# # Attention readout: half-height low-order context products on two row groups, a second transposed-weights copy, and two pairs of small buffers folded together

A Trainium2 kernel in raw Bass, reviewed for correctness before it was run.

## The reference

~~~python
import numpy as np
import jax
import jax.numpy as jnp
def _softmax(x, axis=-1):
    return jax.nn.softmax(x, axis=axis)
def _gelu(x):
    return jax.nn.gelu(x, approximate=True)
def _silu(x):
    return jax.nn.silu(x)
def _sigmoid(x):
    return jax.nn.sigmoid(x)
def _layernorm(x, axis=-1, eps=1e-05):
    m = jnp.mean(x, axis=axis, keepdims=True)
    v = jnp.var(x, axis=axis, keepdims=True)
    return (x - m) / jnp.sqrt(v + eps)
def _scatter_add(tgt, idx, src, axis=0):
    return tgt.at[idx].add(src)
def _segment_sum(src, seg, n):
    return jax.ops.segment_sum(src, seg, n)
kernel_name = 'mk_xattn_ffn_d1_seqx_r2_228e2e'
def setup_inputs(seed: int=0):
    np.random.seed(seed)
    _w = jnp.asarray
    def _rec_inputs():
        import jax
        import jax.numpy as jnp
        _rk = jax.random.key(seed)
        x = -0.000125 + 0.9999 * jax.random.normal(jax.random.fold_in(_rk, 1), (8, 1024, 1024), jnp.float32)
        _lenS = 1024 - jax.random.randint(jax.random.fold_in(_rk, 7), (8,), 0, max(1, 1024 // 4) + 1, jnp.int32)
        _lenS2 = 64 - jax.random.randint(jax.random.fold_in(_rk, 8), (8,), 0, max(1, 64 // 4) + 1, jnp.int32)
        _ctx_2048P = jax.random.normal(jax.random.fold_in(_rk, 11), (8, 16, 1024), jnp.float32)
        _ctx_2048c = jax.random.dirichlet(jax.random.fold_in(_rk, 511), 0.3 * jnp.ones((16,), jnp.float32), (8, 64))
        _ctx_2048t = jnp.einsum('bsk,bkd->bsd', _ctx_2048c, _ctx_2048P)
        _ctx_2048t = _ctx_2048t * jax.lax.rsqrt(jnp.mean(jnp.square(_ctx_2048t)) + 1e-12) * 0.953939
        ctx_2048 = -0.000514642 + 1.00011 * (_ctx_2048t + 0.3 * jax.random.normal(jax.random.fold_in(_rk, 611), (8, 64, 1024), jnp.float32))
        _validS = jnp.arange(1024)[None, :] < _lenS[:, None]
        _validS2 = jnp.arange(64)[None, :] < _lenS2[:, None]
        _causal = jnp.tril(jnp.ones((1024, 1024), dtype=bool))
        mask_BxS2_bk0 = jnp.logical_not(jnp.broadcast_to(_validS2[:, :], (8, 64)))
        return (x, ctx_2048, mask_BxS2_bk0)
    x, ctx_2048, mask_BxS2_bk0 = _rec_inputs()
    def _L0_xattn_setup():
        import jax, jax.numpy as jnp
        import numpy as np
        key = jax.random.key(seed)
        k1, k2, k3 = jax.random.split(key, 3)
        B, S, D, M = (8, 1024, 1024, 128)
        hidden_states = jax.random.normal(k1, (B, S, D), dtype=jnp.float32)
        memory_tokens = jax.random.normal(k2, (B, M, D), dtype=jnp.float32)
        memory_mask = jax.random.randint(k3, (B, M), 0, 2).astype(jnp.bool_)
        return {'hidden_states': hidden_states, 'memory_tokens': memory_tokens, 'memory_mask': memory_mask}
    _L0_xattn_all = _L0_xattn_setup()
    _L0_xattn_in = {k: v for k, v in _L0_xattn_all.items() if k in ()}
    del _L0_xattn_all
    def _L0_ffn_setup():
        import jax, jax.numpy as jnp
        import numpy as np
        NUM_EXPERTS = 8
        RANK = 16
        TOP_K = 2
        SCALING = 32.0 / RANK
        IN_F = 1024
        OUT_F = 1024
        key = jax.random.key(seed)
        k1, k2, k3, k4, k5 = jax.random.split(key, 5)
        B, T = (4, 1024)
        x = jax.random.normal(k1, (B, T, IN_F), dtype=jnp.float32)
        bound_w = 1.0 / np.sqrt(IN_F)
        weight = jax.random.uniform(k2, (OUT_F, IN_F), jnp.float32, -bound_w, bound_w)
        lora_A = jax.random.uniform(k3, (NUM_EXPERTS, RANK, IN_F), jnp.float32, -bound_w, bound_w)
        lora_B = 0.02 * jax.random.normal(k4, (NUM_EXPERTS, OUT_F, RANK), dtype=jnp.float32)
        router_w = jax.random.uniform(k5, (NUM_EXPERTS, IN_F), jnp.float32, -bound_w, bound_w)
        return {'x': x, 'weight': weight, 'lora_A': lora_A, 'lora_B': lora_B, 'router_w': router_w}
    _L0_ffn_all = _L0_ffn_setup()
    _L0_ffn_in = {k: v for k, v in _L0_ffn_all.items() if k in ('weight', 'lora_A', 'lora_B', 'router_w')}
    del _L0_ffn_all
    return {'x': x, 'ctx_2048': ctx_2048, 'mask_BxS2_bk0': mask_BxS2_bk0, 'L0_ffn_weight': _L0_ffn_in['weight'], 'L0_ffn_lora_A': _L0_ffn_in['lora_A'], 'L0_ffn_lora_B': _L0_ffn_in['lora_B'], 'L0_ffn_router_w': _L0_ffn_in['router_w']}
def reference(x, ctx_2048, mask_BxS2_bk0, L0_ffn_weight, L0_ffn_lora_A, L0_ffn_lora_B, L0_ffn_router_w):
    import jax
    import jax.numpy as jnp
    def _L0_xattn_ref(hidden_states, memory_tokens, memory_mask):
        import jax, jax.numpy as jnp
        import numpy as np
        B, S, D = hidden_states.shape
        scale = 1.0 / jnp.sqrt(jnp.asarray(D, hidden_states.dtype))
        scores = jnp.einsum('bsd,bmd->bsm', hidden_states, memory_tokens) * scale
        neg_inf = jnp.asarray(-1e+30, scores.dtype)
        scores = jnp.where(memory_mask[:, None, :], scores, neg_inf)
        attn = jax.nn.softmax(scores, axis=-1)
        readout = jnp.einsum('bsm,bmd->bsd', attn, memory_tokens)
        valid_b = jnp.any(memory_mask, axis=-1)
        out = jnp.where(valid_b[:, None, None], readout, jnp.zeros_like(readout))
        return out
    def _L0_ffn_ref(x, weight, lora_A, lora_B, router_w):
        import jax, jax.numpy as jnp
        import numpy as np
        NUM_EXPERTS = 8
        RANK = 16
        TOP_K = 2
        SCALING = 32.0 / RANK
        IN_F = 1024
        OUT_F = 1024
        B, T, D = x.shape
        N = B * T
        base = jnp.einsum('btd,od->bto', x, weight)
        logits = jnp.einsum('btd,ed->bte', x, router_w)
        probs = jax.nn.softmax(logits, axis=-1)
        topk_vals, topk_idx = jax.lax.top_k(probs, TOP_K)
        topk_vals = topk_vals / topk_vals.sum(axis=-1, keepdims=True)
        w_dense = jnp.zeros((N, NUM_EXPERTS), dtype=x.dtype).at[jnp.arange(N)[:, None], topk_idx.reshape(N, TOP_K)].set(topk_vals.reshape(N, TOP_K))
        x_flat = x.reshape(N, D)
        Ax = jnp.einsum('nd,erd->ner', x_flat, lora_A)
        expert_out = jnp.einsum('ner,ne,eor->no', Ax, w_dense, lora_B) * SCALING
        return base + expert_out.reshape(B, T, OUT_F)
    x = x + _L0_xattn_ref(_layernorm(x, axis=-1), ctx_2048, mask_BxS2_bk0)
    x = x + _L0_ffn_ref(_layernorm(x, axis=-1), L0_ffn_weight, L0_ffn_lora_A, L0_ffn_lora_B, L0_ffn_router_w)
    return x
_drawn_inputs = setup_inputs
def setup_inputs(seed=0):
    import zlib
    import numpy as np
    out = dict(_drawn_inputs(seed))
    spreads = {}
    factors = {}
    for name, (base, spread) in spreads.items():
        noise = np.random.default_rng([zlib.crc32(name.encode()), seed]).standard_normal(out[name].shape)
        drawn = base * np.exp(spread * noise) if base else spread * noise
        out[name] = jnp.asarray(drawn.astype(out[name].dtype))
    for name, factor in factors.items():
        out[name] = (out[name] * factor).astype(out[name].dtype)
    return out
~~~

## The kernel before

This version passed the check below.

Parts that the change does not touch are left out, as marked.

~~~python
import concourse.bass as bass
from concourse import mybir
from contextlib import ExitStack
def xattn_lora_moe_kernel(
    nc: bass.Bass,
    x_in: bass.AP,
    xT_in: bass.AP,
    ctx_in: bass.AP,
    ctxT_in: bass.AP,
    mask_in: bass.AP,
    wT_in: bass.AP,
    bT_in: bass.AP,
    out: bass.AP,
):
    f32 = mybir.dt.float32
    f32r = mybir.dt.float32r
    u8 = mybir.dt.uint8
    u32 = mybir.dt.uint32
    ALU = mybir.AluOpType
    ACT = mybir.ActivationFunctionType
    AX = mybir.AxisListType
    P = 128
    NT, _, D = x_in.shape
    NB, M, _ = ctx_in.shape
    ER, O = bT_in.shape
    WC = wT_in.shape[2]
    LR = WC - O
    E = LR - ER
    R = ER // E
    C = D // P
    HC = C // 2
    H = 512
    TPB = NT // NB
    T2 = 2 * P
    XS = 4
    Q = 4
    QP = P // Q
    DQ = D // Q
    TS = 2
    QS = Q // TS
    EPS = 1e-5
    SCALING = 2.0
    SCALE = float(D) ** -0.5
    MASKED = 1e30
    assert D == 2 * H and O == 2 * H and M * 2 == P and ER == P and TPB % XS == 0
    SIDE = WC // 6 * 2
    W0 = O - 2 * SIDE
    GROUPS = [(0, W0 + LR), (W0 + LR, SIDE), (W0 + LR + SIDE, SIDE)]
    OUTS = [(0, W0), (W0, SIDE), (W0 + SIDE, SIDE)]
    G = len(GROUPS)
    WPARTS = 4
    CP = C // WPARTS
    def count(tile, per, more=0):
        b, j = tile
        return b * (TPB * per) + (j * per + more)
    def after(tile, n):
        return (tile[0], tile[1] + n)
    def exists(tile):
        return not isinstance(tile[0], int) or tile[0] * TPB + tile[1] < NT
    def slot(tile):
        return tile[1] % XS
    def pairs(tile, per, more=0):
        b, j = tile
        return b * (TPB // 2 * per) + (j // 2 * per + more)
    stack = ExitStack()
    with stack:
        def sb(name, shape, dt=f32):
            return stack.enter_context(nc.sbuf_tensor(name, shape, dt))
        def ps(name, shape):
            return stack.enter_context(nc.psum_tensor(name, shape, f32))
        def sem(name):
            return stack.enter_context(nc.semaphore(name))
        w_hi = sb("w_hi", [P, C, WC], f32r)
        w_lo = sb("w_lo", [P, C, WC], f32r)
        b_hi = sb("b_hi", [P, O], f32r)
        b_lo = sb("b_lo", [P, O], f32r)
        w_raw = [sb(f"w_raw{i}", [P, C, GROUPS[0][1]]) for i in range(2)]
        ctxT = sb("ctxT", [P, C, 2 * M], f32r)
        ctx_hi = sb("ctx_hi", [P, D], f32r)
        ctx_lo = sb("ctx_lo", [P, D], f32r)
        ctx_raw = sb("ctx_raw", [P, D])
        ctxT_raw = sb("ctxT_raw", [P, C, M])
        ctxT_centred = sb("ctxT_centred", [P, C, M])
        ctx_sum = sb("ctx_sum", [P, M])
        mask_raw = sb("mask_raw", [P, M], u8)
        mask_f = sb("mask_f", [P, M])
        mask_bias = sb("mask_bias", [P, M])
        any_valid = sb("any_valid", [P, 1])
        x = sb("x", [P, XS, D])
        b_raw = x[:, XS - 1, :]
        xn = sb("xn", [P, D])
        xq = sb("xq", [P, Q, DQ])
        xT_raw = sb("xT_raw", [P, 2, 2, C, P])
        xT_hi = sb("xT_hi", [P, 2, C, P], f32r)
        xT_lo = sb("xT_lo", [P, 2, C, P], f32r)
        sT = sb("sT", [P, T2])
        x2T = sb("x2T", [P, C, P])
        xT2_hi = sb("xT2_hi", [P, 2, C, P], f32r)
        xT2_lo = sb("xT2_lo", [P, 2, C, P], f32r)
        ident = sb("ident", [P, P])
        one_dth = sb("one_dth", [P, P])
        iota8 = sb("iota8", [P, E])
        neg_half = sb("neg_half", [P, 1])
        eps_sum = sb("eps_sum", [P, 1])
        neg_mean1 = sb("neg_mean1", [P, 1])
        sum_sq1 = sb("sum_sq1", [P, 1])
        var_eps1 = sb("var_eps1", [P, 1])
        rstd1 = sb("rstd1", [P, 1])
        first_stats1 = sb("first_stats1", [P, 12])
        first_mean_var1 = sb("first_mean_var1", [P, 2])
        stats2 = sb("stats2", [P, 12])
        mean_var2 = sb("mean_var2", [P, 2])
        var_eps2 = sb("var_eps2", [P, 1])
        rstd2 = sb("rstd2", [P, 1])
        neg_mean2 = sb("neg_mean2", [P, 1])
        shift2 = sb("shift2", [P, 1])
        s_part = sb("s_part", [P, M])
        s_all = sb("s_all", [P, M])
        neg_max = sb("neg_max", [P, 1])
        e_all = sb("e_all", [P, M])
        e_split = sb("e_split", [P, 2 * M], f32r)
        e_sum = sb("e_sum", [P, 1])
        e_inv = sb("e_inv", [P, 1])
        e_scale = sb("e_scale", [P, 1])
        eT = sb("eT", [P, P], f32r)
        top8 = sb("top8", [P, 8])
        top8_at = sb("top8_at", [P, 8], u32)
        top2_at = sb("top2_at", [P, 2])
        gate_num = sb("gate_num", [P, 1])
        gate_den = sb("gate_den", [P, 1])
        gate_inv = sb("gate_inv", [P, 1])
        gate_b = sb("gate_b", [P, E])
        w_dense = sb("w_dense", [P, E])
        h = sb("h", [P, ER])
        hT_hi = sb("hT_hi", [P, P], f32r)
        hT_lo = sb("hT_lo", [P, P], f32r)
        base_ps = [[ps(f"base_ps{g}_{k}", [P, H]) for k in range(2 if g == 0 else 1)] for g in range(G)]
        s_ps = ps("s_ps", [P, H])
        h_ps = ps("h_ps", [P, H])
        ro_ps = ps("ro_ps", [P, D])
        st_ps = ro_ps[:, 0:2 * M]
        et_ps = ro_ps[:, H:H + P]
        def base_bank(tile, g):
            return base_ps[g][tile[1] % len(base_ps[g])]
        def lr_ps(tile):
            return base_bank(tile, 0)[:, W0:W0 + LR]
        def half(t, i):
            return t[:, i * H:(i + 1) * H]
        def chunks(t, i):
            return t[:, i * HC:(i + 1) * HC, :].rearrange("p c n -> p (c n)")
        def w_columns(t, g):
            c0, n = GROUPS[g]
            return t[:, :, c0:c0 + n]
        def w_part(t, g, r):
            return w_columns(t, g)[:, r * CP:(r + 1) * CP, :]
        def raw_part(g, r):
            return w_raw[g % 2][:, r * CP:(r + 1) * CP, 0:GROUPS[g][1]]
        x_loaded = [sem(f"x_loaded{s}") for s in range(XS)]
        stored = [sem(f"stored{s}") for s in range(XS)]
        xT_loaded = [[sem(f"xT_loaded{k}_{i}") for i in range(2)] for k in range(2)]
        ctxT_loaded = sem("ctxT_loaded")
        ctx_loaded = [sem(f"ctx_loaded{i}") for i in range(3)]
        w_loaded = [[sem(f"w_loaded{g}_{r}") for r in range(WPARTS)] for g in range(G)]
        b_loaded = sem("b_loaded")
        CONSTANTS = E + 4
        constants_ready = sem("constants_ready")
        ident_zeroed = sem("ident_zeroed")
        waits_alone = sem("waits_alone")
        w_hi_done = [sem(f"w_hi_done{g}") for g in range(G)]
        w_split = [[sem(f"w_split{g}_{r}") for r in range(WPARTS)] for g in range(G)]
        b_hi_done = sem("b_hi_done")
        b_split = sem("b_split")
        ctx_sum_done = sem("ctx_sum_done")
        ctx_mean_done = sem("ctx_mean_done")
        ctx_centred = sem("ctx_centred")
        ctxT_hi_done = sem("ctxT_hi_done")
        ctxT_split = sem("ctxT_split")
        ctx_hi_done = sem("ctx_hi_done")
        ctx_split = sem("ctx_split")
        mask_step = sem("mask_step")
        ln1_step = sem("ln1_step")
        var_eps1_done = sem("var_eps1_done")
        rstd1_done = sem("rstd1_done")
        xT_hi_done = sem("xT_hi_done")
        xT_split = sem("xT_split")
        first_sT_done = sem("first_sT_done")
        first_sT_copied = sem("first_sT_copied")
        first_ln1_step = sem("first_ln1_step")
        sT_done = sem("sT_done")
        sT_copied = sem("sT_copied")
        scores_done = sem("scores_done")
        softmax_step = sem("softmax_step")
        exp_done = sem("exp_done")
        e_split_done = sem("e_split_done")
        eT_done = sem("eT_done")
        eT_copied = sem("eT_copied")
        readout_done = sem("readout_done")
        x1_done = sem("x1_done")
        ln2_step = sem("ln2_step")
        rstd2_done = sem("rstd2_done")
        neg_mean2_done = sem("neg_mean2_done")
        shift2_done = sem("shift2_done")
        xn_done = sem("xn_done")
        xq_loaded = sem("xq_loaded")
        x2T_done = sem("x2T_done")
        x2T_hi_done = sem("x2T_hi_done")
        x2T_split = sem("x2T_split")
        lr_done = sem("lr_done")
        router_step = sem("router_step")
        gate_exp_done = sem("gate_exp_done")
        h_done = sem("h_done")
        hT_done = sem("hT_done")
        hT_hi_done = sem("hT_hi_done")
        hT_split = sem("hT_split")
        base_done = sem("base_done")
        FREE = 2 * G
        out_done = sem("out_done")
        block = stack.enter_context(nc.Block())
# ... lines 219 to 292 left out
            pool.wait_ge(ident_zeroed, 1)
            pool.affine_select(out=ident[:, :], in_=ident[:, :], compare_op=ALU.not_equal, fill=1.0,
                               base=0, pattern=[[-1, P]], channel_multiplier=1).then_inc(constants_ready, 1)
            for e in range(E):
                pool.memset(iota8[:, e:e + 1], float(e)).then_inc(constants_ready, 1)
            pool.memset(one_dth[:, :], 1.0 / D).then_inc(constants_ready, 1)
            pool.memset(neg_half[:, :], -0.5).then_inc(constants_ready, 1)
            pool.memset(eps_sum[:, :], EPS * D).then_inc(constants_ready, 1)
            pool.wait_ge(constants_ready, CONSTANTS)
            def norm1(tile):
                pool.wait_ge(ln1_step, count(tile, 2, 2))
                pool.tensor_tensor(var_eps1[:, :], sum_sq1[:, :], eps_sum[:, :], ALU.add).then_inc(var_eps1_done, 1)
                pool.wait_ge(var_eps1_done, count(tile, 1, 1))
                pool.tensor_tensor(rstd1[:, :], var_eps1[:, :], neg_half[:, :], ALU.pow).then_inc(rstd1_done, 1)
            def norm2(tile):
                pool.wait_ge(ln2_step, count(tile, 4, 4))
                pool.tensor_tensor(rstd2[:, :], var_eps2[:, :], neg_half[:, :], ALU.pow).then_inc(rstd2_done, 1)
                pool.wait_ge(neg_mean2_done, count(tile, 1, 1))
                pool.wait_ge(rstd2_done, count(tile, 1, 1))
                pool.tensor_tensor(shift2[:, :], neg_mean2[:, :], rstd2[:, :], ALU.mult).then_inc(shift2_done, 1)
            def step(tile):
                if exists(after(tile, 2)):
                    norm1(after(tile, 2))
                    norm2(after(tile, 2))
            norm1((0, 0))
            pool.wait_ge(softmax_step, 2)
            norm1((0, 1))
            w_low(pool, 0, 0)
            norm2((0, 0))
            w_low(pool, 0, 2)
            w_low(pool, 1, 0)
            w_low(pool, 1, 1)
            norm2((0, 1))
            w_low(pool, 1, 2)
            w_low(pool, 1, 3)
            w_low(pool, 2, 0)
            w_low(pool, 2, 1)
            pool.wait_ge(b_loaded, 16)
            pool.tensor_copy(b_hi[:, :], b_raw).then_inc(b_hi_done, 1)
            for j in range(TPB):
                step((0, j))
            with pool.Fori(1, NB - 1) as b:
                for j in range(TPB):
                    step((b, j))
            for j in range(TPB):
                step((NB - 1, j))
        @block.scalar
        def _(act):
            def ctxT_high(b):
                act.wait_ge(ctx_centred, b + 1)
                act.copy(ctxT[:, :, 0:M], ctxT_centred[:, :, :]).then_inc(ctxT_hi_done, 1)
            def ctx_high(b):
                act.wait_ge(ctx_loaded[0], b * 16 + 16)
                act.wait_ge(ctx_loaded[1], b * 16 + 16)
                act.wait_ge(readout_done, count((b, 0), 2))
                act.copy(ctx_hi[:, :], ctx_raw[:, :]).then_inc(ctx_hi_done, 1)
            def norm1_mean(tile):
                b, j = tile
                xs = x[:, slot(tile), :]
                junk = x2T[:, :, :].rearrange("p c n -> p (c n)")
                act.wait_ge(x_loaded[slot(tile)], b * (16 * TPB // XS) + 16 * (j // XS + 1))
                act.wait_ge(rstd1_done, count(tile, 1))
                if not isinstance(b, int) or b > 0 or j > 1:
                    act.wait_ge(x2T_split, count(tile, 2, -2))
                act.activation(junk, xs, ACT.Identity, scale=-1.0 / D, accum_out=neg_mean1[:, :]).then_inc(ln1_step, 1)
            def norm1_squares(tile):
                xs = x[:, slot(tile), :]
                junk = x2T[:, :, :].rearrange("p c n -> p (c n)")
                act.wait_ge(ln1_step, count(tile, 2, 1))
                act.activation(junk, xs, ACT.Square, bias=neg_mean1[:, :], accum_out=sum_sq1[:, :]).then_inc(ln1_step, 1)
            def xT_high(tile, i):
                b, j = tile
                k = j // 2 % 2
                act.wait_ge(xT_loaded[k][i], b * (16 * TPB // 4) + 16 * (j // 4 + 1))
                act.wait_ge(sT_done, pairs(tile, 1))
                act.copy(xT_hi[:, i], xT_raw[:, k, i]).then_inc(xT_hi_done, 1)
            def sT_copy(tile):
                act.wait_ge(sT_done, pairs(tile, 1, 1))
                act.wait_ge(scores_done, count(tile, 1))
                act.copy(sT[:, :], s_ps[:, 0:T2]).then_inc(sT_copied, 1)
            def softmax_exp(tile):
                act.wait_ge(softmax_step, count(tile, 5, 3))
                act.wait_ge(e_split_done, count(tile, 1))
                act.wait_ge(x1_done, count(tile, 2))
                act.wait_ge(eT_done, count(tile, 1))
                act.activation(e_all[:, :], s_all[:, :], ACT.Exp, bias=neg_max[:, :],
                               accum_out=e_sum[:, :]).then_inc(exp_done, 1)
                act.activation(e_split[:, 0:M], s_all[:, :], ACT.Exp, bias=neg_max[:, :]).then_inc(exp_done, 1)
            def eT_copy(tile):
                act.wait_ge(eT_done, count(tile, 1, 1))
                act.wait_ge(readout_done, count(tile, 2))
                act.copy(eT[:, :], et_ps).then_inc(eT_copied, 1)
            def norm2(tile):
                act.wait_ge(shift2_done, count(tile, 1, 1))
                act.wait_ge(x2T_done, count(tile, TS))
                act.activation(xn[:, :], x[:, slot(tile), :], ACT.Identity, bias=shift2[:, :],
                               scale=rstd2[:, :]).then_inc(xn_done, 1)
            def x2T_high(tile):
                act.wait_ge(x2T_done, count(tile, TS, TS))
                for i in range(2):
                    act.copy(chunks(xT2_hi[:, tile[1] % 2], i), chunks(x2T, i)).then_inc(x2T_hi_done, 1)
            def gate_exp(tile):
                act.wait_ge(router_step, count(tile, 7, 1))
                act.activation(gate_num[:, :], top8[:, 0:1], ACT.Exp, bias=top8[:, 1:2],
                               scale=-1.0).then_inc(gate_exp_done, 1)
            def hT_high(tile):
                act.wait_ge(hT_done, count(tile, 1, 1))
                act.copy(hT_hi[:, :], h_ps[:, 0:P]).then_inc(hT_hi_done, 1)
            def first_sT_copy():
                act.wait_ge(first_sT_done, 1)
                act.copy(sT[:, 0:P], s_ps[:, 0:P]).then_inc(first_sT_copied, 1)
            def second_sT_copy():
                act.wait_ge(sT_done, 1)
                act.copy(sT[:, P:T2], s_ps[:, P:T2]).then_inc(sT_copied, 1)
            def first_norm2():
                act.wait_ge(shift2_done, 1)
                act.activation(xn[:, :].rearrange("p (c a n) -> p a c n", a=Q, n=QP),
                               x[:, 0, :].rearrange("p (a c n) -> p a c n", a=Q, n=QP), ACT.Identity,
                               bias=shift2[:, :], scale=rstd2[:, :]).then_inc(xn_done, 1)
            def first_x2T_high():
                for i in range(2):
                    act.wait_ge(x2T_done, i + 1)
                    act.copy(chunks(xT2_hi[:, 0], i), base_bank((0, 0), 1 + i)[:, :]).then_inc(x2T_hi_done, 1)
            def w_high(g, r):
                act.wait_ge(w_loaded[g][r], 16)
                act.copy(w_part(w_hi, g, r), raw_part(g, r)).then_inc(w_hi_done[g], 1)
            def step(tile):
                b, j = tile
                nxt, nxt2 = after(tile, 1), after(tile, 2)
                if exists(nxt):
                    norm2(nxt)
                if exists(nxt2):
                    norm1_mean(nxt2)
                gate_exp(tile)
                if exists(nxt2):
                    norm1_squares(nxt2)
                if j % 2 == 0 and exists(nxt2):
                    sT_copy(nxt2)
                if j == TPB - 2 and exists((b, TPB)):
                    ctx_high(b + 1)
                if j % 2 == 0 and exists(after(tile, 4)):
                    for i in range(2):
                        xT_high(after(tile, 4), i)
                if exists(nxt2):
                    softmax_exp(nxt2)
                if j == TPB - 3 and exists((b, TPB)):
                    ctxT_high(b + 1)
                hT_high(tile)
                if exists(nxt2):
                    eT_copy(nxt2)
                if exists(nxt):
                    x2T_high(nxt)
            act.dma_start(xT_raw[:, 0, 0], xT_in[0]).then_inc(xT_loaded[0][0], 16)
            act.dma_start(x[:, 1, :], x_in[1]).then_inc(x_loaded[1], 16)
            act.dma_start(xT_raw[:, 0, 1], xT_in[1]).then_inc(xT_loaded[0][1], 16)
            xT_high((0, 0), 0)
            ctxT_high(0)
            norm1_mean((0, 0))
            norm1_squares((0, 0))
            first_sT_copy()
            ctx_high(0)
            softmax_exp((0, 0))
            xT_high((0, 0), 1)
            eT_copy((0, 0))
            for r in range(3):
                w_high(0, r)
            second_sT_copy()
            w_high(0, 3)
            first_norm2()
            softmax_exp((0, 1))
            first_x2T_high()
            eT_copy((0, 1))
            for r in range(WPARTS):
                w_high(1, r)
            for i in range(2):
                xT_high((0, 2), i)
            norm2((0, 1))
            gate_exp((0, 0))
            for r in range(WPARTS):
                w_high(2, r)
            sT_copy((0, 2))
            norm1_mean((0, 2))
            norm1_squares((0, 2))
            softmax_exp((0, 2))
            hT_high((0, 0))
# ... lines 478 to 489 left out
        def _(dve):
            def ctx_low(b):
                dve.wait_ge(ctx_hi_done, b + 1)
                dve.tensor_tensor(ctx_lo[:, :], ctx_raw[:, :], ctx_hi[:, :].bitcast(f32),
                                  ALU.subtract).then_inc(ctx_split, 1)
            def mask(b):
                dve.wait_ge(ctx_loaded[2], b * 16 + 16)
                dve.tensor_copy(mask_f[:, :], mask_raw[:, :]).then_inc(mask_step, 1)
                dve.wait_ge(mask_step, b * 3 + 1)
                dve.tensor_scalar(mask_bias[:, :], mask_f[:, :], -1.0, MASKED, ALU.add, ALU.mult)\
                   .then_inc(mask_step, 1)
                dve.reduce_max(any_valid[:, :], mask_f[:, :], AX.X).then_inc(mask_step, 1)
            def ctx_sum_chunks(b):
                dve.wait_ge(ctxT_loaded, b * 16 + 16)
                dve.tensor_reduce(out=ctx_sum[:, :], in_=ctxT_raw[:, :, :].rearrange("p c m -> p m c"), axis=AX.X,
                                  op=ALU.add).then_inc(ctx_sum_done, 1)
            def ctx_centre(b):
# ... lines 507 to 514 left out
            def first_norm1_stats():
                dve.wait_ge(x_loaded[1], 16)
                for i in range(2):
                    dve.bn_stats(first_stats1[:, 6 * i:6 * i + 6], half(x[:, 1, :], i)).then_inc(first_ln1_step, 1)
                dve.wait_ge(first_ln1_step, 2)
                dve.sem_inc(waits_alone, 1)
# ... lines 521 to 536 left out
            def softmax_scores(tile):
# ... lines 538 to 541 left out
                dve.wait_ge(scores_done, count(tile, 1, 1))
                dve.scalar_tensor_tensor(out=s_part[:, :], in0=st_ps[:, M:2 * M], scalar=rstd1[:, :],
                                         in1=mask_bias[:, :], op0=ALU.mult, op1=ALU.add).then_inc(softmax_step, 1)
                dve.wait_ge(softmax_step, count(tile, 5, 1))
                dve.scalar_tensor_tensor(out=s_all[:, :], in0=st_ps[:, 0:M], scalar=rstd1[:, :],
                                         in1=s_part[:, :], op0=ALU.mult, op1=ALU.add).then_inc(softmax_step, 1)
                dve.wait_ge(softmax_step, count(tile, 5, 2))
                dve.tensor_reduce(out=neg_max[:, :], in_=s_all[:, :], axis=AX.X, op=ALU.max,
                                  negate=True).then_inc(softmax_step, 1)
            def softmax_split(tile):
                dve.wait_ge(exp_done, count(tile, 2, 2))
                dve.tensor_tensor(e_split[:, M:2 * M], e_all[:, :], e_split[:, 0:M].bitcast(f32),
                                  ALU.subtract).then_inc(e_split_done, 1)
                dve.reciprocal(e_inv[:, :], e_sum[:, :]).then_inc(softmax_step, 1)
                dve.wait_ge(softmax_step, count(tile, 5, 4))
                dve.tensor_tensor(e_scale[:, :], e_inv[:, :], any_valid[:, :], ALU.mult).then_inc(softmax_step, 1)
            def add_readout(tile):
                dve.wait_ge(softmax_step, count(tile, 5, 5))
                for i in range(2):
                    xh = half(x[:, slot(tile), :], i)
                    dve.wait_ge(readout_done, count(tile, 2, i + 1))
                    dve.scalar_tensor_tensor(out=xh, in0=half(ro_ps, i), scalar=e_scale[:, :], in1=xh,
                                             op0=ALU.mult, op1=ALU.add).then_inc(x1_done, 1)
            def norm2_stats(tile):
                dve.wait_ge(x1_done, count(tile, 2, 2))
                for i in range(2):
                    dve.bn_stats(stats2[:, 6 * i:6 * i + 6], half(x[:, slot(tile), :], i)).then_inc(ln2_step, 1)
                dve.wait_ge(ln2_step, count(tile, 4, 2))
                dve.sem_inc(waits_alone, 1)
# ... lines 571 to 652 left out
            def add_bases(tile):
                for g in range(G):
                    add_base(tile, g)
            dve.sem_inc(out_done, FREE)
            dve.wait_ge(constants_ready, CONSTANTS)
            ctx_sum_chunks(0)
            ctx_centre(0)
            xT_low((0, 0), 0)
            ctxT_low(0)
            mask(0)
            first_norm1_stats()
            softmax_scores((0, 0))
            ctx_low(0)
            softmax_split((0, 0))
            xT_low((0, 0), 1)
            add_readout((0, 0))
            norm2_stats((0, 0))
            softmax_scores((0, 1))
            w_low(dve, 0, 1)
            softmax_split((0, 1))
            first_x2T_low()
            w_low(dve, 0, 3)
            add_readout((0, 1))
            norm2_stats((0, 1))
            for i in range(2):
                xT_low((0, 2), i)
            router_top((0, 0))
            router_gate((0, 0))
            w_low(dve, 2, 2)
            w_low(dve, 2, 3)
            softmax_scores((0, 2))
            b_low()
            softmax_split((0, 2))
            hT_low((0, 0))
            for i in range(TS):
                x2_transposes((0, 1), i)
            x2T_low((0, 1))
            xT_low((0, 4), 0)
            add_readout((0, 2))
            norm2_stats((0, 2))
            add_bases((0, 0))
            for b in range(NB):
                for j in range(1 if b == 0 else 0, TPB):
                    step((b, j))
                    add_bases((b, j))
        @block.tensor
        def _(pe):
            def three(out_, a_hi, a_lo, w_h, w_l, start, stop, again=False):
                pe.matmul(out_, a_hi, w_h, start=start, stop=False, skip_group_check=again)
                pe.matmul(out_, a_hi, w_l, start=False, stop=False, skip_group_check=again)
                return pe.matmul(out_, a_lo, w_h, start=False, stop=stop, skip_group_check=again)
            def ctx_mean(b):
                pe.wait_ge(ctx_sum_done, b + 1)
                pe.matmul(h_ps[:, P:P + M], one_dth[:, :], ctx_sum[:, :], start=True, stop=True).then_inc(ctx_mean_done, 1)
            def first_scores(i):
                pe.wait_ge(xT_split, i + 1)
                cols = s_ps[:, i * P:(i + 1) * P]
                for c in range(C):
                    pe.matmul(cols, ctxT[:, c, :], xT_hi[:, i, c, :], start=(c == 0), stop=False)
                    mm = pe.matmul(cols, ctxT[:, c, :], xT_lo[:, i, c, :], start=False, stop=(c == C - 1))
                mm.then_inc(first_sT_done if i == 0 else sT_done, 1)
            def pair_scores(tile):
                b, j = tile
                if j % TPB == 0:
                    pe.wait_ge(ctxT_split, b + j // TPB + 1)
                pe.wait_ge(xT_split, pairs(tile, 2, 2))
                for c in range(C):
                    pe.matmul(s_ps[:, 0:T2], ctxT[:, c, :], xT_hi[:, :, c, :], start=(c == 0), stop=False)
                    mm = pe.matmul(s_ps[:, 0:T2], ctxT[:, c, :], xT_lo[:, :, c, :], start=False, stop=(c == C - 1))
                mm.then_inc(sT_done, 1)
            def first_x2_transposes():
                pe.wait_ge(xn_done, 1)
                for i in range(2):
                    for c in range(HC):
                        k = (i * HC + c) * P
                        mm = pe.transpose(base_bank((0, 0), 1 + i)[:, c * P:(c + 1) * P], xn[:, k:k + P], ident[:, :])
                    mm.then_inc(x2T_done, 1)
            def warm(n):
                for _ in range(n):
                    pe.matmul(base_bank((0, 1), 0)[:, 0:P], ident[:, :], ident[:, :], start=True, stop=True)
            def scores(tile):
                k = tile[1] % 2
                pe.wait_ge(sT_copied, pairs(tile, 1, 1))
                pe.wait_ge(x1_done, count(tile, 2))
                pe.transpose(st_ps, sT[:, k * P:(k + 1) * P], ident[:, :]).then_inc(scores_done, 1)
            def e_transpose(tile):
                pe.wait_ge(e_split_done, count(tile, 1, 1))
                pe.transpose(et_ps, e_split[:, :].bitcast(f32), ident[:, :]).then_inc(eT_done, 1)
            def readout(tile):
                b, j = tile
                if j % TPB == 0:
                    pe.wait_ge(ctx_split, b + j // TPB + 1)
                pe.wait_ge(eT_copied, count(tile, 1, 1))
                for i in range(2):
                    pe.matmul(half(ro_ps, i), eT[:, :], half(ctx_hi, i), start=True, stop=False)
                    pe.matmul(half(ro_ps, i), eT[:, :], half(ctx_lo, i), start=False, stop=True)\
                      .then_inc(readout_done, 1)
            def base(tile, g, chunks_):
                k = tile[1] % 2
                ps_ = base_bank(tile, g)[:, 0:GROUPS[g][1]]
                if chunks_[0] == 0:
                    pe.wait_ge(out_done, count(tile, G, FREE - len(base_ps[g]) * G + g + 1))
                for c in chunks_:
                    if g == 0 and c % HC == 0:
                        pe.wait_ge(x2T_split, count(tile, 2, c // HC + 1))
                    mm = three(ps_, xT2_hi[:, k, c, :], xT2_lo[:, k, c, :], w_columns(w_hi, g)[:, c, :],
                               w_columns(w_lo, g)[:, c, :], c == 0, g == 0 and c == C - 1)
                if g == 0 and c == C - 1:
                    mm.then_inc(lr_done, 1)
            def first_base(g, product):
                ps_ = base_bank((0, 0), g)[:, 0:GROUPS[g][1]]
                for c in range(C):
                    if product == 0 and c % CP == 0:
                        pe.wait_ge(w_hi_done[g], c // CP + 1)
                    if product == 2 and c % CP == 0:
                        pe.wait_ge(w_split[g][c // CP], 1)
                    if g == 0 and c % HC == 0 and product == 0:
                        pe.wait_ge(x2T_hi_done, c // HC + 1)
                    if g == 0 and c % HC == 0 and product == 1:
                        pe.wait_ge(x2T_split, c // HC + 1)
                    a = xT2_lo if product == 1 else xT2_hi
                    w = w_lo if product == 2 else w_hi
                    mm = pe.matmul(ps_, a[:, 0, c, :], w_columns(w, g)[:, c, :], start=(product == 0 and c == 0),
                                   stop=(g == 0 and product == 2 and c == C - 1))
                if g == 0 and product == 2:
                    mm.then_inc(lr_done, 1)
            def h_transpose(tile):
                pe.wait_ge(h_done, count(tile, 1, 1))
                pe.transpose(h_ps[:, 0:P], h[:, :], ident[:, :]).then_inc(hT_done, 1)
            def lora_second(tile, g):
                o0, n = OUTS[g]
                if isinstance(tile[0], int) and tile == (0, 0):
                    pe.wait_ge(b_split, 1)
                pe.wait_ge(hT_split, count(tile, 1, 1))
                three(base_bank(tile, g)[:, 0:n], hT_hi[:, :], hT_lo[:, :], b_hi[:, o0:o0 + n], b_lo[:, o0:o0 + n],
                      False, True, again=(g == 0)).then_inc(base_done, 1)
            def step(tile):
                b, j = tile
                nxt, nxt2 = after(tile, 1), after(tile, 2)
                base(tile, 0, range(C))
                if j == TPB - 3 and exists((b, TPB)):
                    ctx_mean(b + 1)
                if j % 2 == 0 and exists(nxt2):
                    pair_scores(nxt2)
                base(tile, 1, range(4))
                if exists(nxt2):
                    scores(nxt2)
                base(tile, 1, range(4, C))
                if j == TPB - 3 and exists((b, TPB)):
                    pe.wait_ge(ctx_centred, b + 2)
                base(tile, 2, range(1))
                h_transpose(tile)
                base(tile, 2, range(1, 3))
                if exists(nxt2):
                    e_transpose(nxt2)
                base(tile, 2, range(3, 5))
                if exists(nxt2):
                    readout(nxt2)
                base(tile, 2, range(5, C))
                for g in range(G):
                    lora_second(tile, g)
            pe.wait_ge(constants_ready, CONSTANTS)
            warm(5)
            ctx_mean(0)
            warm(6)
            pe.wait_ge(ctxT_split, 1)
            first_scores(0)
            pe.wait_ge(first_sT_copied, 1)
            pe.transpose(st_ps, sT[:, 0:P], ident[:, :]).then_inc(scores_done, 1)
            warm(8)
            e_transpose((0, 0))
            readout((0, 0))
            first_scores(1)
            warm(1)
            scores((0, 1))
            warm(8)
            first_x2_transposes()
            e_transpose((0, 1))
            first_base(0, 0)
            readout((0, 1))
            first_base(0, 1)
            first_base(0, 2)
            for product in range(3):
                first_base(1, product)
            pair_scores((0, 2))
            first_base(2, 0)
            scores((0, 2))
            first_base(2, 1)
            h_transpose((0, 0))
# ... lines 842 to 854 left out
def kernel(x, ctx_2048, mask_BxS2_bk0, L0_ffn_weight, L0_ffn_lora_A, L0_ffn_lora_B, L0_ffn_router_w):
# ... lines 856 to 859 left out
    P = 128
# ... lines 861 to 869 left out
    B, S, D = x.shape
    E, R, _ = lora_a.shape
    O = weight.shape[0]
# ... lines 873 to 881 left out
    }
    nc = bacc.Bacc("TRN2", target_bir_lowering=False, num_devices=1)
    args = [nc.dram_tensor(f"in_{n}", a.shape, mb.dt.from_np(a.dtype), kind="ExternalInput").ap()
            for n, a in arrays.items()]
    out = nc.dram_tensor("out", (B * S // P, P, O), mb.dt.float32, kind="ExternalOutput").ap()
# ... lines 887 to 890 left out
~~~

## The change

The readout multiplies split softmax weights by a split context. The change drops the product of the two low parts and keeps only the high weights times `ctx_lo`, so each of these matmuls contracts 64 rows instead of 128. The product for output half 0 uses partitions 0 to 63. The one for half 1 uses partitions 64 to 127, fed by a shifted copy `eT_again`, so the two matmuls sit in different row groups and different PSUM banks and can overlap. The space for `eT_again` comes from letting `ctx_sum` share `mask_f` and `e_all` share `s_part`.

~~~diff
--- before.py
+++ after.py
@@ -80,11 +80,11 @@
         ctx_lo = sb("ctx_lo", [P, D], f32r)
         ctx_raw = sb("ctx_raw", [P, D])
         ctxT_raw = sb("ctxT_raw", [P, C, M])
         ctxT_centred = sb("ctxT_centred", [P, C, M])
-        ctx_sum = sb("ctx_sum", [P, M])
         mask_raw = sb("mask_raw", [P, M], u8)
         mask_f = sb("mask_f", [P, M])
+        ctx_sum = mask_f
         mask_bias = sb("mask_bias", [P, M])
         any_valid = sb("any_valid", [P, 1])
         x = sb("x", [P, XS, D])
         b_raw = x[:, XS - 1, :]
@@ -116,14 +116,15 @@
         shift2 = sb("shift2", [P, 1])
         s_part = sb("s_part", [P, M])
         s_all = sb("s_all", [P, M])
         neg_max = sb("neg_max", [P, 1])
-        e_all = sb("e_all", [P, M])
+        e_all = s_part
         e_split = sb("e_split", [P, 2 * M], f32r)
         e_sum = sb("e_sum", [P, 1])
         e_inv = sb("e_inv", [P, 1])
         e_scale = sb("e_scale", [P, 1])
         eT = sb("eT", [P, P], f32r)
+        eT_again = sb("eT_again", [P, P], f32r)
         top8 = sb("top8", [P, 8])
         top8_at = sb("top8_at", [P, 8], u32)
         top2_at = sb("top2_at", [P, 2])
         gate_num = sb("gate_num", [P, 1])
@@ -381,8 +382,9 @@
             def eT_copy(tile):
                 act.wait_ge(eT_done, count(tile, 1, 1))
                 act.wait_ge(readout_done, count(tile, 2))
                 act.copy(eT[:, :], et_ps).then_inc(eT_copied, 1)
+                act.copy(eT_again[M:P, :], et_ps[0:M, :]).then_inc(eT_copied, 1)
             def norm2(tile):
                 act.wait_ge(shift2_done, count(tile, 1, 1))
                 act.wait_ge(x2T_done, count(tile, TS))
                 act.activation(xn[:, :], x[:, slot(tile), :], ACT.Identity, bias=shift2[:, :],
@@ -741,13 +743,16 @@
             def readout(tile):
                 b, j = tile
                 if j % TPB == 0:
                     pe.wait_ge(ctx_split, b + j // TPB + 1)
-                pe.wait_ge(eT_copied, count(tile, 1, 1))
+                pe.wait_ge(eT_copied, count(tile, 2, 1))
                 for i in range(2):
                     pe.matmul(half(ro_ps, i), eT[:, :], half(ctx_hi, i), start=True, stop=False)
-                    pe.matmul(half(ro_ps, i), eT[:, :], half(ctx_lo, i), start=False, stop=True)\
-                      .then_inc(readout_done, 1)
+                pe.wait_ge(eT_copied, count(tile, 2, 2))
+                pe.matmul(half(ro_ps, 0), eT[0:M, :], half(ctx_lo, 0)[0:M, :], start=False, stop=True)\
+                  .then_inc(readout_done, 1)
+                pe.matmul(half(ro_ps, 1), eT_again[M:P, :], half(ctx_lo, 1)[M:P, :], start=False, stop=True)\
+                  .then_inc(readout_done, 1)
             def base(tile, g, chunks_):
                 k = tile[1] % 2
                 ps_ = base_bank(tile, g)[:, 0:GROUPS[g][1]]
                 if chunks_[0] == 0:
~~~

## The check

The check is the build for the chip, then a run in the instruction-level simulator with its race detector on. The run must end, and the outputs must be finite and agree with the reference within bounds. The ways it can end:

A. it passes
B. a data race: two accesses to the same memory (SBUF, PSUM or DRAM) that nothing orders, a PSUM bank conflict among them
C. a semaphore race: a wait that different increments can meet, or an increment or clear that is not ordered with a wait and can change what the wait sees
D. deadlock or hang: instructions wait on each other for ever, whether the build finds the cycle, the simulator stops, or the run times out
E. NaN or inf turns up in an output or on the way
F. wrong values: finite, but they differ from the reference by more than the check allows
G. a read of memory that was never written or still holds another tile's data, or an access out of bounds
H. the build refuses the kernel: no space, an operand or instruction that the hardware rules do not allow, or a check of the builder such as low-precision accumulation
I. the chip stops the program with an error

## The review, before the run

**`et_ps` against the readout matmuls (least trust).** `et_ps = ro_ps[:, H:H + P]` is the first 128 columns of the second bank of `ro_ps`. `half(ro_ps, 1)` is `ro_ps[:, 512:1024]`, so it contains `et_ps`.

ACT now reads `et_ps` twice per tile. The first read is `act.copy(eT[:, :], et_ps)`, and the second is `act.copy(eT_again[M:P, :], et_ps[0:M, :])`. Each raises `eT_copied` by 1.

For tile 0, PE waits for `count(tile, 2, 1)` = 1, which only the first copy has to meet. It then runs both trips of `for i in range(2)`. Trip 0 writes bank 0 and is harmless. Trip 1 writes `half(ro_ps, 1)` with `start=True`, over the bytes the second copy reads. The wait for `count(tile, 2, 2)` = 2 comes only after that loop.

No other edge helps. ACT's second copy waits for nothing that PE does later, and between the two waits PE waits for nothing else. The read on partitions 0–63, columns 512–639 and the matmul write are therefore unordered, in the same bank and the same quadrants. The Trainium skill's PSUM page also calls a TensorE write beside a ScalarE read in one bank and quadrant a collision.

The first trip's matmul may delay the second in time, but that is not an order. The old code had a single copy, and its wait covered both halves. The fault exists on every tile, starting with `readout((0, 0))`. Moving the second wait before the `i = 1` matmul would close it.

**Semaphore counts.** `eT_copied` rises by 2 per tile, always from ACT in order, and both visible waits use `per` = 2. `readout_done` still rises by 2 per tile. The half 0 increment comes first, as `add_readout` expects with `i + 1`.

**Reuse of `eT` and `eT_again`.** `act.wait_ge(readout_done, count(tile, 2))` holds both copies until the previous tile's last matmul has finished. Safe.

**`e_all = s_part`.** DVE reads `s_part` for `s_all` and then waits for step 2. ACT writes `e_all` only after step 3. DVE reads it after `exp_done`. The next `s_part` write waits for `scores_done`, which follows `x1_done` and the readout of the previous tile. Safe.

**`ctx_sum = mask_f`.** In the prologue, `ctx_sum_chunks(0)` and `ctx_centre(0)` come before `mask(0)`. Centring needs the mean that PE computes from `ctx_sum`, so PE has finished reading. For later batches the placement is in code left out. `any_valid` forces `mask(b + 1)` after the last split of batch b, and PE's wait on `ctx_centred` in step `TPB - 3` forces centring before `hT_low`. The sharing is plausible though not fully visible.

**Matmul shapes.** `eT[0:M]` pairs with `ctx_lo[0:M]`, and `eT_again[M:P]` with `ctx_lo[M:P]`. Start partitions are 0 and 64, and both operands match in each pair. Outputs go to separate banks, so the row groups do not share one. Each accumulation group starts with its own `start=True` in its own bank, so holding both open is fine.

**Uninitialised reads.** `eT_again[0:M]` is never written and never read.

**Space.** Two [P, 64] fp32 buffers go (512 bytes per partition) and one [P, 128] buffer comes (512 bytes). Balanced.

**Numerics.** Rows 0 to 63 of `et_ps` hold the high weights, and context rows are duplicated in both halves. Only low times low is lost, which is negligible.

**Build.** The ACT copy from partition 0 to 64 and the fp32r matmul on row group 64 are new forms. Both look legal.

Chances: A 4%, B 87%, C 1%, D 1%, E 1%, F 2%, G 1%, H 3%, I 0%.

Forecast: B

## The result

The version failed with a data race.

~~~text
PsumBankConflict: PSUM bank conflict (core 0): PE WRITE(ro_ps) and the earlier Activation READ(ro_ps) both use PSUM bank 7, partitions 0-31, and nothing orders them: the earlier instruction is Activation instruction #14 and engine PE is only synchronized with Activation instructions through #13. Two engines may not access one 2048-byte PSUM bank within the same 32-partition quadrant at the same time, reads included and whether or not their bytes overlap (here partitions 0-63 on Activation and 0-127 on PE): the bank is one single-ported RAM per partition and the hardware does not arbitrate. On trn2 the NEFF runs to completion and NRT reports TRAINIUM_NC_ERROR_TYPE_PSUM_COLLISION (NRT_EXEC_COMPLETED_WITH_ERR, code 1004), a colliding read can return corrupted data and a colliding Activation or DVE write is mostly dropped; measured for every pairing of a PE write, an Activation read or write and a DVE read or write in one block, clean across quadrants and across banks. Order the two with a semaphore wait, or put them on different banks. (neuron-cc's scheduler fences such pairs, in a pass concourse does not run; Tile serializes the accesses to each PSUM bank.)
Prior Instruction I-805 : ACT TensorCopy out=[dt.float32r@eT_again_set+8192:[[128, 64], [1, 128]]] in=[dt.float32@ro_ps_set+512:[[1024, 64], [1, 128]]]  update:S[eT_copied]++1
Current Instruction I-5756 :  PE Matmult out=[dt.float32@ro_ps_set+512:[[1024, 128], [1, 512]]] in=[dt.float32r@ctx_hi_set+512:[[1024, 128], [1, 512]], dt.float32r@eT_set:[[128, 128], [1, 128]]] start_tensor_calc=True stop_tensor_calc=False tile_size=(128, 128) tile_position=(0, 0) 
~~~

## The repair

A later version passed the same check. Against the failing version:

~~~diff
--- before.py
+++ after.py
@@ -377,19 +377,20 @@
                 act.wait_ge(x1_done, count(tile, 2))
                 act.wait_ge(eT_done, count(tile, 1))
                 act.activation(e_all[:, :], s_all[:, :], ACT.Exp, bias=neg_max[:, :],
                                accum_out=e_sum[:, :]).then_inc(exp_done, 1)
                 act.activation(e_split[:, 0:M], s_all[:, :], ACT.Exp, bias=neg_max[:, :]).then_inc(exp_done, 1)
             def eT_copy(tile):
                 act.wait_ge(eT_done, count(tile, 1, 1))
                 act.wait_ge(readout_done, count(tile, 2))
                 act.copy(eT[:, :], et_ps).then_inc(eT_copied, 1)
-                act.copy(eT_again[M:P, :], et_ps[0:M, :]).then_inc(eT_copied, 1)
+                act.wait_ge(eT_copied, count(tile, 2, 1))
+                act.copy(eT_again[M:P, :], eT[0:M, :].bitcast(f32)).then_inc(eT_copied, 1)
             def norm2(tile):
                 act.wait_ge(shift2_done, count(tile, 1, 1))
                 act.wait_ge(x2T_done, count(tile, TS))
                 act.activation(xn[:, :], x[:, slot(tile), :], ACT.Identity, bias=shift2[:, :],
                                scale=rstd2[:, :]).then_inc(xn_done, 1)
             def x2T_high(tile):
                 act.wait_ge(x2T_done, count(tile, TS, TS))
                 for i in range(2):
                     act.copy(chunks(xT2_hi[:, tile[1] % 2], i), chunks(x2T, i)).then_inc(x2T_hi_done, 1)
~~~

## Why

**The lines.** `et_ps = ro_ps[:, H:H + P]` is a view of `ro_ps` that starts at column 512. `half(ro_ps, 1)` covers columns 512 to 1023, so `et_ps` lies inside the bank that readout half 1 writes.

The change gives `et_ps` a second reader on ACT, `act.copy(eT_again[M:P, :], et_ps[0:M, :]).then_inc(eT_copied, 1)`. On PE it splits the wait in two. `pe.wait_ge(eT_copied, count(tile, 2, 1))` stands before the loop over `ctx_hi`, and `pe.wait_ge(eT_copied, count(tile, 2, 2))` stands after it.

**How the message follows.** For tile `(0, 0)` the first wait asks for 1, which the copy into `eT` supplies. PE then issues trip 0 of the loop into the first bank and trip 1 into `half(ro_ps, 1)` with `start=True`. Only after trip 1 does PE ask for 2, the increment of the second copy.

PE may therefore write the bank while ACT is still reading it. In the version before the change there was one copy and one increment, so the same place in the code covered every reader.

The printed operands identify the pair. The prior instruction writes `eT_again_set+8192`, which is row 64 of a 128-column tensor, and reads `ro_ps_set+512` over 64 partitions and 128 columns. The current one writes `ro_ps_set+512` over 128 partitions and 512 columns, reads `ctx_hi_set+512` and `eT_set`, and has `start_tensor_calc=True stop_tensor_calc=False`. That is trip `i = 1`.

"PE is only synchronized with Activation instructions through #13" is the wait for the first copy, and #14 is the second copy. This fits tile `(0, 0)` if the numbering starts at 1, counts ACT's three `dma_start` calls and leaves out the waits. Ten copies and activations then run up to the first copy, which makes it #13. The numbering rule itself is not shown.

**The repair.** The second copy now reads `eT[0:M, :].bitcast(f32)`, which is SBUF. Only the first copy still reads `et_ps`, and its increment is the one PE waits for before the loop. The conflicting read is gone, so this is a cure and does not merely quiet the checker.

The new `act.wait_ge(eT_copied, count(tile, 2, 1))` orders ACT's read of `eT` after ACT's own write of it. It does nothing for PSUM; the changed source operand requires it.

The PE lines did not change. The second PE wait still orders the writing of `eT_again` before the matmul that reads it. While ACT reads `eT` for the second copy, PE may read it too, and two reads do not conflict. The next tile's first copy waits for `readout_done`, which PE raises only after that second wait.

`ctx_sum = mask_f`, `e_all = s_part` and the half-height matmuls are not part of the reported conflict. The repair diff does not touch them, and the repaired version passed.

**Another repair, not run.** Wait for `count(tile, 2, 2)` before the `i = 1` matmul of the loop. That would order the PSUM read, but PE would then hold that matmul until the second copy ends.

**Not settled.** No run shows whether the two instructions overlap in time. The checker reports missing order, not an observed corruption.

## On a chip

Yes, it can do harm where the two accesses meet: the Trainium skill's PSUM page says a TensorE write beside a ScalarE read in one bank and quadrant raises `PSUM_COLLISION`, ends with status 1004 and can hand the reader wrong data. The code shows also that the matmul overwrites the very columns the copy reads, so a late copy would fill `eT_again[M:P, :]` with partial readout sums. Whether the timing would bring them together on each tile is not shown by any run.

## The review in hindsight

The review named the fault, the two instructions and the right letter. The deciding step was to expand the view: `half(ro_ps, 1)` "contains `et_ps`". It then compared each PE wait with the increment it needs: 1 before the loop, 2 only after the loop's second matmul. It also refused to take the first trip's duration as an order ("may delay the second in time, but that is not an order").

Its suggested fix, an earlier second wait, differs from the repair that passed. That repair keeps the PE waits and takes the second copy's input from SBUF.

At least one statement rests on code that is left out: "context rows are duplicated in both halves" depends on the context loads. The passing run with the same matmuls agrees with it.

## What to carry to other kernels

When a change adds a second reader of a PSUM region and splits a wait by semaphore count, find the next instruction that writes that bank and check that its wait covers the last read, not only the first. Expand every view to bank and columns before judging, because a scratch region may lie inside an accumulator under another name. Where a second copy of the same data is needed, one way is to take it from the SBUF copy after a wait on that copy's increment; here that left `et_ps` with one reader, which the existing wait already covered.
